# A change to a kernel

A Trainium2 kernel in raw Bass. Each change is traced through the code before it is run; then its result is given, and at the end why.

## The inputs

From the reference program:

~~~python
kernel_name = 'mk_seq_preln_d1_jaxref_r8_b95a69'
~~~

The reference program's inputs, by name, type and shape:

~~~text
L0_attn_x: float32 [4, 512, 128]
L0_attn_ln_g: float32 [128]
L0_attn_ln_b: float32 [128]
L0_attn_W_in: float32 [128, 512]
L0_attn_conv_w: float32 [256, 4]
L0_attn_conv_b: float32 [256]
L0_attn_W_xp: float32 [256, 40]
L0_attn_W_dt: float32 [8, 256]
L0_attn_b_dt: float32 [256]
L0_attn_A_log: float32 [256, 16]
L0_attn_D_param: float32 [256]
L0_attn_W_out: float32 [256, 128]
L0_attn_res_scale: float32 [1]
L0_ffn_t_emb: float32 [4, 128]
L0_ffn_sw1: float32 [128, 256]
L0_ffn_sb1: float32 [256]
L0_ffn_sw3: float32 [128, 256]
L0_ffn_sb3: float32 [256]
L0_ffn_sw2: float32 [256, 128]
L0_ffn_sb2: float32 [128]
L0_ffn_w1: float32 [8, 128, 128]
L0_ffn_b1: float32 [8, 128]
L0_ffn_w2: float32 [8, 128, 128]
L0_ffn_b2: float32 [8, 128]
~~~

## The kernel

This version passes the check below. Parts that the changes do not touch are left out, as marked.

~~~python
import concourse.bass as bass
from concourse import mybir
from contextlib import ExitStack
SEQS, T, D = 4, 512, 128
E, N, R, TAPS = 256, 16, 8, 4
HALF = 2
CH = T // 128
EXPERTS, CLASS = 8, T // 8
HID = 256
VECS = 2 + 5 * HALF + EXPERTS
VECS1 = 2 + 2 * HALF
EPS = 1e-5
KEEP = T + TAPS - 1
PAIRS = N // 2
WARM = 10
# ... lines 16 to 59 stand in the diff
    "POOL": [("fac2", 3), ("x1b", 3)],
    "SP": [("store", 2), ("store", 3)],
}
SPARE = ("g0", "g1", "eu0", "eu1", "fo")
TAKES = {"u0a": ["u0"], "u1a": ["u1"], "fo0": ["fo"],
# ... lines 65 to 70 stand in the diff
        yield ("unit", u)
# ... lines 72 to 80 stand in the diff
             if item[0] in steps and (item[0] != "tr1" or item[1] in VIA_RING) for name in steps[item[0]]]
    names = [(name, b) for name, b in names if b < SEQS - 1 or name not in spare]
    return {name: u for u, name in enumerate(names)}
# ... lines 84 to 88 left out
def build(nc, x, ln_g, ln_b, W_in, conv_w, conv_b, W_xp, W_dt, b_dt, A_log, D_param, W_out, res_scale,
# ... lines 90 to 94 left out
    with ExitStack() as ctx:
        def sb(name, shape, dt=f32):
            return ctx.enter_context(nc.sbuf_tensor(name, shape, dt))
        def ps(name, shape):
            return ctx.enter_context(nc.psum_tensor(name, shape, f32))
        def sem(name):
            return ctx.enter_context(nc.semaphore(name))
        ident = sb("ident", [128, 128])
        vec_rows, vec_rows2 = sb("vec_rows", [VECS1, 128]), sb("vec_rows2", [VECS - VECS1, 128])
        cols = sb("cols", [128, VECS])
        g_col, b_col = cols[:, 0:1], cols[:, 1:2]
        cb_col, dtb_col, d_col, sb1_col, sb3_col = (cols[:, 2 + 2 * i:4 + 2 * i] for i in range(5))
# ... lines 107 to 112 left out
        a_log, a_exp, a_neg = sb("a_log", [128, HALF, N]), sb("a_exp", [128, HALF, N]), sb("a_neg", [128, HALF, N])
        w_out = sb("w_out", [128, HALF, D])
        rs_col = sb("rs_col", [128, 1])
# ... lines 116 to 123 stand in the diff
        mv1, mv2 = sb("mv1", [128, SEQS, CH, 2]), sb("mv2", [128, SEQS, CH, 2])
        both, inv1, scale_r, shift_r, inv2 = (
            sb(n, [128, SEQS, CH]) for n in ("both", "inv1", "scale_r", "shift_r", "inv2"))
        shift2, k_eps = sb("shift2", [128, SEQS, CH]), sb("k_eps", [128, SEQS, CH])
# ... lines 128 to 139 stand in the diff
        x1, x1b = sb("x1", [128, CH, D]), sb("x1b", [128, CH, D])
        xn2, xT = sb("xn2", [128, CH, D]), sb("xT", [128, T])
        hs1 = sb("hs1", [128, HALF, T])
        he = sb("he", [128, EXPERTS, 2 * CLASS])
        xn = [hs1[:, b].rearrange("p (c d) -> p c d", c=CH) for b in range(2)]
        xn += [he[:, CH * b:CH * b + CH] for b in range(2)]
        fo = hs1[:, 0]
        res = sb("res", [128, 2, CH, D])
        yacc = ps("yacc", [128, T])
        h = ps("h", [128, 2, T])
        decay = [ps(f"decay{i}", [128, T]) for i in range(DECAYS)]
        bank = [ps(f"bank{i}", [128, T]) for i in range(BANKS)]
        spare = {"g0": h[:, 0], "g1": h[:, 1], "eu0": decay[0], "eu1": decay[1], "fo": decay[2]}
        x_in = [sem(f"x_in{b}") for b in range(SEQS)]
        in_vecs, in_vecs2, in_w_in, in_w_mid, in_w_scan, in_w_ffn = (
# ... lines 155 to 170 stand in the diff
            sem(n) for n in ("decay_ok", "drive_ok", "scan_ok", "hc_ok", "hcp_ok", "yacc_ok"))
        yd_ok, yg_ok, x1_ok, x1b_ok, xn2_ok, xT_ok = (sem(n) for n in ("yd_ok", "yg_ok", "x1_ok", "x1b_ok", "xn2_ok", "xT_ok"))
# ... lines 173 to 198 stand in the diff
                eng.wait_ge(e2h_ok, 1)
            if b >= 1:
# ... lines 201 to 215 stand in the diff
            return b, hf, p
        block = ctx.enter_context(nc.Block())
        @block.sync
# ... lines 219 to 225 stand in the diff
                                 conv_w.rearrange("e k -> (e k)").partition_broadcast(128)).then_inc(in_w_in, 16)
            for i, vec in enumerate((D_param, sb1, sb3, b1)):
                src = vec if len(vec.shape) == 2 else vec.rearrange("(h p) -> h p", p=128)
                sp.dma_start(vec_rows2[2 * i:2 * i + src.shape[0], :], src).then_inc(in_vecs2, 16)
            sp.dma_start(bias_rows[0:EXPERTS, :], b2).then_inc(in_w_ffn, 16)
            sp.dma_start(bias_rows[EXPERTS:EXPERTS + 1, :], sb2.rearrange("(o d) -> o d", o=1)).then_inc(in_w_ffn, 16)
            sp.dma_start(route_sb[:, :, :], route).then_inc(in_w_ffn, 16)
            sp.dma_start(w_out[:, :, :], W_out.rearrange("(h p) d -> p h d", p=128)).then_inc(in_w_ffn, 16)
            sp.dma_start(w_s1[:, :], sw1).then_inc(in_w_ffn, 16)
            sp.dma_start(w_s3[:, :], sw3).then_inc(in_w_ffn, 16)
            sp.dma_start(w_s2[:, :, :], sw2.rearrange("(h p) d -> p h d", p=128)).then_inc(in_w_ffn, 16)
            sp.dma_start(w_e1[:, :, :], w1.rearrange("e c h -> c e h")).then_inc(in_w_ffn, 16)
            sp.dma_start(w_e2, w2.rearrange("e h c -> h e c")).then_inc(in_w_ffn, 16)
            sp.dma_start(rs_col[:, :], res_scale.partition_broadcast(128)).then_inc(in_w_ffn, 16)
            def load_bc(b, p):
# ... lines 241 to 247 stand in the diff
            for item in order("SP"):
                if item[0] == "unit":
                    b, hf, p = parts(item[1])
                    if hf == 1 and b < SEQS - 1:
                        load_bc(b + 1, p)
                if item[0] == "bc_out":
                    b = item[1]
                    sp.wait_ge(small_ok, b + 1)
                    sp.dma_start(bc_scratch[b].rearrange("n k t -> (n k) t"), small[0:ROW_DT, b % 2, :]).then_inc(bc_out, 16)
                    sp.wait_ge(bc_out, 16 * (b + 1))
# ... lines 258 to 260 left out
                if item[0] == "store":
                    b = item[1]
                    sp.wait_ge(res_ok, b + 1)
# ... lines 264 to 266 left out
            for i in range(2):
                sp.wait_ge(stored[i], 32 * (SEQS // 2))
        @block.gpsimd
        def _(pool):
            chain, tt = [0], nc.gpsimd.tensor_tensor
            def link(ins):
                chain[0] += 1
                ins.then_inc(pool_chain, 1)
                pool.wait_ge(pool_chain, chain[0])
            pool.dma_start(xp_in[:, :, :], W_xp.rearrange("(h p) r -> p h r", p=128)).then_inc(in_w_mid, 16)
            pool.dma_start(w_dt[ROW_DT:ROWS, :], W_dt).then_inc(in_w_mid, 16)
            pool.dma_start(a_log[:, :, :], A_log.rearrange("(h p) n -> p h n", p=128)).then_inc(in_w_scan, 16)
# ... lines 279 to 285 stand in the diff
                                    pattern=[[-1, 128]], channel_multiplier=1).then_inc(const_ok, 1)
            nc.gpsimd.memset(xnT[:, :, 0:TAPS - 1], 0.0).then_inc(pad_ok, 1)
            def unit(g):
                b, hf, p = parts(g)
                if p == 0:
                    pool.wait_ge(wdt_ok, 2 * b + hf + 1)
                if hf == 0:
                    pool.wait_ge(bcbc_in[p], 16 * (b + 1))
# ... lines 294 to 307 stand in the diff
                if s == "unit":
                    g = item[1]
                    if g == 0:
# ... lines 311 to 317 stand in the diff
                    if g >= 1 and on_pool(g - 1):
                        c_multiply(g - 1)
                    if g + LEAD < UNITS:
                        unit(g + LEAD)
                elif s == "fac1":
                    seqs = slice(0, 1) if b == 0 else slice(1, SEQS)
                    pool.wait_ge(var1_ok, 2 * seqs.stop)
                    tt(out=both[:, seqs, :], in0=both[:, seqs, :], in1=k_mhalf[:, seqs, :], op=ALU.pow).then_inc(fac1_ok, 1)
                elif s == "facr":
                    link(tt(out=inv1[:, :, :], in0=inv1[:, :, :], in1=k_mhalf[:, :, :], op=ALU.pow))
# ... lines 328 to 335 stand in the diff
                    pool.wait_ge(mv2_ok, CH * (b + 1))
                    link(tt(out=inv2[:, b, :], in0=mv2[:, b, :, 1], in1=k_eps[:, b, :], op=ALU.add))
                    link(tt(out=inv2[:, b, :], in0=inv2[:, b, :], in1=k_mhalf[:, b, :], op=ALU.pow))
                    link(tt(out=shift2[:, b, :], in0=inv2[:, b, :], in1=mv2[:, b, :, 0], op=ALU.mult))
                    tt(out=shift2[:, b, :], in0=shift2[:, b, :], in1=k_mone[:, b, :], op=ALU.mult).then_inc(fac2_ok, 1)
                elif s == "x1b":
                    if b == 0:
# ... lines 343 to 349 stand in the diff
            for i, vec in enumerate((ln_g, ln_b, conv_b, b_dt)):
                row = i if i < 2 else 2 * i - 2
                src = vec.rearrange("(h p) -> h p", p=128)
                act.dma_start(vec_rows[row:row + src.shape[0], :], src).then_inc(in_vecs, 16)
            def full(step, b):
                act.wait_ge(filled, FILLED[step, b] + 1)
                if (step, b) not in USES:
                    return spare[step], None
                u = USES[step, b]
                return bank[u % BANKS], u % BANKS
# ... lines 360 to 367 stand in the diff
                n = 2 * p + k
                if p == 0:
# ... lines 370 to 376 stand in the diff
                    act.wait_ge(yd_ok, 2 * (b - 1))
                fn(u2[:, b % 2, hf], m[:, :], ACT.Silu, bias=cb_col[:, hf:hf + 1]).then_inc(u2_ok, 1)
                act.wait_ge(u2_ok, 2 * b + hf + 1)
                act.sem_inc(freed[k], 1)
            def silu_z(hf, b):
# ... lines 382 to 389 stand in the diff
                    g = item[1]
                    if g == 0:
                        act.wait_ge(aneg_ok, 1)
                        for r in range(DECAYS):
                            decay_row(r)
# ... lines 395 to 404 stand in the diff
                elif s == "gelu":
                    nc.scalar.preload_act_table_set("gelu_and_others")
                elif s == "cols":
                    m, k = full(s, b)
                    fn(cols[:, 0:VECS1], m[:, 0:VECS1], ACT.Identity).then_inc(cols_ok, 1)
                    act.wait_ge(cols_ok, 1)
                    act.sem_inc(freed[k], 1)
# ... lines 412 to 430 stand in the diff
                    act.wait_ge(facr_ok, 1)
                    act.wait_ge(xn_ok, b + 1)
                    for c in range(CH):
                        fn(xin[:, b, c, :], xin[:, b, c, :], ACT.Identity, scale=scale_r[:, b, c:c + 1],
# ... lines 435 to 471 stand in the diff
                        act.wait_ge(xT_ok, b)
                    for c in range(CH):
                        fn(xn2[:, c, :], x1[:, c, :], ACT.Identity, scale=inv2[:, b, c:c + 1],
                           bias=shift2[:, b, c:c + 1]).then_inc(xn2_ok, 1)
                elif s == "tr2":
                    m, k = full(s, b)
                    fn(xT[:, :], m[:, :], ACT.Identity).then_inc(xT_ok, 1)
# ... lines 479 to 492 stand in the diff
                            e = 4 * part + i
# ... lines 494 to 500 stand in the diff
                    m, k = full(s, b)
                    fn(fo[:, :], m[:, :], ACT.Identity).then_inc(fo_ok, 1)
                    act.wait_ge(fo_ok, b + 1)
                    free(k)
        @block.tensor
# ... lines 506 to 512 stand in the diff
                u = USES[step, b]
                if u >= BANKS:
                    pe.wait_ge(freed[u % BANKS], u // BANKS)
                return bank[u % BANKS]
            def taken(step, b):
                return bank[USES[step, b] % BANKS] if (step, b) in USES else spare[step]
# ... lines 519 to 525 stand in the diff
                    pe.wait_ge(yd_ok, 2 * b + hf)
# ... lines 527 to 542 stand in the diff
                        mm(yacc[:, 0:128], ident[:, :], ident[:, :], start=True, stop=True)
                elif s == "cols":
                    pe.wait_ge(in_vecs, 16 * 4)
                    nc.tensor.transpose(take(s, b)[:, 0:VECS1], vec_rows[:, :], ident[0:VECS1, 0:VECS1]).then_inc(filled, 1)
                elif s == "cols2":
                    pe.wait_ge(in_vecs2, 16 * 4)
                    rows = VECS - VECS1
                    nc.tensor.transpose(take(s, b)[:, 0:rows], vec_rows2[:, :], ident[0:rows, 0:rows]).then_inc(filled, 1)
# ... lines 551 to 559 stand in the diff
                    for c in range(CH):
                        ins = nc.tensor.transpose(m[:, c * 128:(c + 1) * 128], xn[b][:, c, :], ident[:, :])
                    ins.then_inc(filled if b in VIA_RING else early_ok, 1)
                elif s in ("u0a", "u0b", "u1a", "u1b"):
                    hf = int(s[1])
                    m = take(s[:2], b) if s[2] == "a" else taken(s[:2], b)
                    if s == "u0a":
                        if b == 0:
                            pe.wait_ge(pad_ok, 1)
                        pe.wait_ge(xnT_ok, b + 1)
                    for k in ((0, 1) if s[2] == "a" else (2, 3)):
                        if b == 0 and hf == 0:
                            pe.wait_ge(conv_ok, k + 1)
                        ins = mm(m[:, :], w_conv[:, k, hf * 128:(hf + 1) * 128], xnT[:, b, k:k + T],
                                 start=(k == 0), stop=(k == TAPS - 1))
                    if s[2] == "b":
                        ins.then_inc(filled, 1)
# ... lines 577 to 581 left out
                elif s == "xd":
# ... lines 583 to 586 left out
                    for hf in range(HALF):
                        ins = mm(m[0:ROWS, :], w_xp[:, hf, :], u2[:, b % 2, hf], start=(hf == 0), stop=(hf == 1))
# ... lines 589 to 595 left out
                elif s == "wo":
                    m = take(s, b)
                    pe.wait_ge(yg_ok, 2 * (b + 1))
                    for c in range(CH):
                        for hf in range(HALF):
                            ins = mm(m[:, c * D:(c + 1) * D], yg[:, hf, c * 128:(c + 1) * 128], w_out[:, hf, :],
                                     start=(hf == 0), stop=(hf == 1))
                    ins.then_inc(filled, 1)
                elif s == "tr2":
                    m = take(s, b)
                    pe.wait_ge(xn2_ok, CH * (b + 1))
                    for c in range(CH):
                        ins = nc.tensor.transpose(m[:, c * 128:(c + 1) * 128], xn2[:, c, :], ident[:, :])
# ... lines 609 to 615 left out
                elif s in ("eu0", "eu1"):
                    m = take(s, b)
                    for i in range(4):
                        e = 4 * int(s[2]) + i
                        ins = mm(m[:, i * 128:(i + 1) * 128].rearrange("p (k i) -> p k i", k=2), w_e1[:, e, :],
# ... lines 621 to 627 left out
                elif s in ("fo1", "fo2"):
# ... lines 629 to 633 left out
                    for e in range(4 * part - 4, 4 * part):
                        ins = mm(by_class(m[:, :])[:, classes_of(e), :], w_e2h[:, e, :],
# ... lines 636 to 638 left out
                elif s == "bt":
                    m = take(s, b)
                    pe.wait_ge(fo_ok, b + 1)
                    for c in range(CH):
                        ins = nc.tensor.transpose(m[:, c * 128:(c + 1) * 128], fo[:, c * 128:(c + 1) * 128], ident[:, :])
                    ins.then_inc(filled, 1)
        @block.vector
        def _(dve):
            v = nc.vector
            def full(step, b):
                dve.wait_ge(filled, FILLED[step, b] + 1)
                if (step, b) not in USES:
                    return spare[step], None
                u = USES[step, b]
                return bank[u % BANKS], u % BANKS
            def free(k):
                if k is not None:
                    dve.sem_inc(freed[k], 1)
            def stats(src, stat, mv, stat_ok, mv_ok, b):
                for c in range(CH):
                    v.bn_stats(out=stat[:, b, c, :], in_=src[:, c, :]).then_inc(stat_ok, 1)
                for c in range(CH):
                    dve.wait_ge(stat_ok, CH * b + c + 1)
                    v.bn_aggr(out=mv[:, b, c, :], in_=stat[:, b, c, :]).then_inc(mv_ok, 1)
                dve.wait_ge(mv_ok, CH * (b + 1))
            for item in order("DVE"):
                s, b = item[0], item[1]
# ... lines 666 to 674 stand in the diff
                        dve.wait_ge(decay_ok, r + 1)
                        if g == 0:
                            dve.wait_ge(drive_ok, k + 1)
                        v.tensor_tensor_scan((h_sb if on_pool(g) else h)[:, k], decay[r % DECAYS][:, :], drive[:, g % DRIVES, k], 0.0,
                                             ALU.mult, ALU.add).then_inc(scan_ok, 1)
                    if on_pool(g):
                        continue
# ... lines 682 to 695 stand in the diff
                    stats(xin[:, b], stat1, mv1, stat1_ok, mv1_ok, b)
                    v.tensor_scalar(both[:, b, :], mv1[:, b, :, 1], 1.0 + EPS, EPS * EPS, ALU.mult, ALU.add).then_inc(var1_ok, 1)
                    v.tensor_scalar(inv1[:, b, :], mv1[:, b, :, 1], EPS, None, ALU.add).then_inc(var1_ok, 1)
                elif s == "w_conv":
                    dve.wait_ge(in_w_in, 32)
                    for k in range(TAPS):
                        v.tensor_tensor(out=w_conv[:, k, :], in0=w_in[:, 0:E], in1=taps[:, :, k],
                                        op=ALU.mult).then_inc(conv_ok, 1)
                elif s == "w_xp":
                    dve.wait_ge(in_w_mid, 32)
                    for hf in range(HALF):
                        rows = w_xp[:, hf, 0:ROW_DT].rearrange("p (n k) -> p n k", k=2)
                        v.tensor_copy(rows[:, :, 0], xp_in[:, hf, R:R + N]).then_inc(xpw_ok, 1)
                        v.tensor_copy(rows[:, :, 1], xp_in[:, hf, R + N:R + 2 * N]).then_inc(xpw_ok, 1)
                        v.tensor_copy(w_xp[:, hf, ROW_DT:ROWS], xp_in[:, hf, 0:R]).then_inc(xpw_ok, 1)
                elif s == "a_neg":
# ... lines 712 to 717 stand in the diff
                    dve.sem_inc(freed[k], 1)
                elif s == "xn":
                    dve.wait_ge(fac1_ok, min(b, 1) + 1)
                    for c in range(CH):
                        ins = v.tensor_scalar(xn[b][:, c, :], xin[:, b, c, :], mv1[:, b, c, 0:1], both[:, b, c:c + 1],
                                              ALU.subtract, ALU.mult)
                    ins.then_inc(xn_ok, 1)
# ... lines 725 to 733 stand in the diff
                        dve.wait_ge(xT_ok, b)
                    for c in range(CH):
                        v.tensor_scalar(xn2[:, c, :], x1[:, c, :], mv2[:, b, c, 0:1], inv2[:, b, c:c + 1],
# ... lines 737 to 752 stand in the diff
                    dve.wait_ge(yacc_ok, PAIRS * (q + 1))
                    if b == 0:
# ... lines 755 to 764 stand in the diff
                elif s == "wo":
                    m, k = full(s, b)
                    dve.wait_ge(xres_ok, CH * (b + 1))
                    if b >= 1:
                        dve.wait_ge(xn2_ok, CH * b)
                        dve.wait_ge(x1b_ok, b)
                    v.scalar_tensor_tensor(out=x1[:, :, :].rearrange("p c d -> p (c d)"), in0=m[:, :], scalar=rs_col[:, :],
                                           in1=xin[:, b].rearrange("p c d -> p (c d)"),
                                           op0=ALU.mult, op1=ALU.add).then_inc(x1_ok, 1)
                    dve.wait_ge(x1_ok, b + 1)
                    dve.sem_inc(freed[k], 1)
                elif s == "ln2":
                    stats(x1, stat2, mv2, stat2_ok, mv2_ok, b)
                elif s in ("g0", "g1"):
# ... lines 779 to 781 left out
                    v.scalar_tensor_tensor(out=hs1[:, hf], in0=m[:, :], scalar=sb3_col[:, hf:hf + 1], in1=hs1[:, hf],
                                           op0=ALU.add, op1=ALU.mult).then_inc(hs_ok, 1)
# ... lines 784 to 799 left out
def kernel(**inputs):
# ... lines 801 to 811 left out
    for j in range(8):
        at = slice(64 * (j % 2), 64 * (j % 2) + 64)
# ... lines 814 to 822 left out
~~~

## The check

Each version is built for the chip and then run in the instruction-level simulator with its race detector on. The run must end, and the outputs must be finite and agree with the reference within bounds. A version can fail by a data race, a semaphore race, a deadlock, NaN or inf, wrong values, a read of memory that it has not written, or a refusal by the build. The simulator fills memory that was never written with NaN and refuses most reads of bytes that still belong to an earlier tile.

## Change 1, to the kernel above

~~~diff
--- before.py
+++ after.py
@@ -16,44 +16,43 @@
 UNITS = SEQS * N
 DECAYS, DRIVES, HCS, BANKS = 3, 3, 3, 2
 LEAD = 2
-ON_POOL = (2, 6)
+ON_POOL = (1, 5)
 VIA_RING = (0, 2, 3)
 ROW_DT, ROWS = 2 * N, 2 * N + R
 FIRST = {
     "PE": [("warm", 0), ("cols", 0), ("tr1", 0), ("u0a", 0), ("u0b", 0), ("u1a", 0), ("u1b", 0), ("xd", 0),
-           ("tr1", 1), ("dt0", 0), ("dt1", 0), ("u0a", 1)],
-    "ACT": [("cols", 0), ("tr1", 0), ("a_exp", 0), ("u0", 0), ("u1", 0), ("log_exp", 0), ("xd", 0), ("relu0", 0),
-            ("exp0", 0), ("ln0", 0)],
+           ("tr1", 1), ("dt0", 0)],
+    "ACT": [("cols", 0), ("tr1", 0), ("a_exp", 0), ("u0", 0), ("u1", 0), ("soft", 0), ("xd", 0), ("sp0", 0), ("exp", 0)],
     "DVE": [("ln1", 0), ("xn", 0), ("w_conv", 0), ("w_xp", 0), ("ln1", 1), ("ln1", 2), ("ln1", 3), ("a_neg", 0),
-            ("xn", 1), ("xn", 2), ("xn", 3), ("tr1", 1), ("soft", 0)],
+            ("xn", 1), ("xn", 2), ("xn", 3), ("tr1", 1), ("wdt0", 0)],
     "POOL": [("fac1", 0), ("fac1", 1), ("facr", 0)],
     "SP": [("bc_out", 0)],
 }
 EARLY = {
-    "PE": {3: [("z0", 0), ("z1", 0)], 4: [("cols2", 0)], 5: [("tr1", 2)], 8: [("tr1", 3)], 10: [("bias", 0)]},
+    "PE": {0: [("dt1", 0)], 5: [("cols2", 0)], 6: [("tr1", 2)], 8: [("tr1", 3)], 10: [("bias", 0)],
+           11: [("z0", 0), ("z1", 0)]},
     "DVE": {5: [("cols2", 0)], 11: [("bias", 0)]},
-    "ACT": {1: [("xres", 0)], 2: [("xres", 1)], 6: [("tr1", 2)], 9: [("tr1", 3)], 12: [("xres", 2)], 13: [("xres", 3)]},
-    "POOL": {}, "SP": {},
+    "ACT": {1: [("sp1", 0)], 6: [("tr1", 2)], 8: [("tr1", 3), ("xres", 0)], 10: [("xres", 1)], 11: [("z", 0)],
+            13: [("xres", 2)], 14: [("xres", 3)]},
+    "POOL": {2: [("wdt1", 0)], 13: [("gate0", 0)]}, "SP": {},
 }
 PROJ = {
-    "PE": {-1: ["u0a"], 0: ["u0b"], 1: ["u1a"], 2: ["u1b"], 3: ["z0", "z1"], 5: ["xd"], 6: ["dt0"], 14: ["dt1"]},
-    "ACT": {3: ["uz"], 5: ["xd"], 7: ["relu0"], 8: ["exp0", "ln0"], 9: ["one0"], 15: ["relu1"], 16: ["exp1", "ln1"],
-            17: ["one1"]},
+    "PE": {0: ["u0a"], 1: ["u0b"], 2: ["u1a"], 3: ["u1b"], 4: ["xd"], 7: ["z0", "z1"], 9: ["dt0", "dt1"]},
+    "ACT": {3: ["u"], 4: ["xd"], 7: ["z"], 9: ["sp"]},
     "DVE": {},
-    "POOL": {10: ["cor0"], 11: ["sum0"], 12: ["dt0"], 13: ["wdt0"], 18: ["cor1"], 19: ["sum1"], 20: ["dt1"], 21: ["wdt1"]},
-    "SP": {7: ["bc_out"]},
+    "POOL": {10: ["wdt0"], 12: ["wdt1"]},
+    "SP": {5: ["bc_out"]},
 }
-PROJ_0 = {"ACT": {16: ["relu1", "exp1", "ln1"], 17: ["one1"]}, "POOL": PROJ["POOL"], "PE": {}, "DVE": {}, "SP": {}}
 FFN = {
-    "PE": {4: ["wo"], 8: ["tr2"], 9: ["s0", "s1"], 10: ["g0"], 11: ["g1"], 12: ["eu0", "eu1"], 13: ["fo0"],
-           14: ["fo1", "fo2"], 20: ["bt"]},
-    "ACT": {7: ["xn2"], 8: ["tr2"], 9: ["s"], 13: ["eu"], 15: ["fo"]},
-    "DVE": {-8: ["y0"], 0: ["y1"], 5: ["wo", "ln2"], 11: ["g0"], 12: ["g1"], 21: ["bt"]},
-    "POOL": {-7: ["gate0"], 1: ["gate1"], 6: ["fac2"], 9: ["x1b"]},
+    "PE": {5: ["wo"], 9: ["tr2"], 11: ["s0", "s1"], 12: ["g0", "g1"], 13: ["eu0", "eu1"], 14: ["fo0"],
+           15: ["fo1", "fo2"], 20: ["bt"]},
+    "ACT": {7: ["xn2"], 9: ["tr2"], 11: ["s"], 13: ["eu"], 15: ["fo"]},
+    "DVE": {-8: ["y0"], 0: ["y1"], 5: ["wo", "ln2"], 12: ["g0", "g1"], 21: ["bt"]},
+    "POOL": {-7: ["gate0"], 1: ["gate1"], 6: ["fac2"], 8: ["x1b"]},
     "SP": {21: ["store"]},
 }
 LAST = {
-    "PE": [("acc", 3), ("bt", 2), ("wo", 3), ("tr2", 3), ("s0", 3), ("s1", 3), ("eu0", 3), ("eu1", 3), ("g0", 3),
+    "PE": [("acc", 3), ("bt", 2), ("wo", 3), ("hot", 24), ("tr2", 3), ("s0", 3), ("s1", 3), ("eu0", 3), ("eu1", 3), ("g0", 3),
            ("g1", 3), ("fo0", 3), ("fo1", 3), ("fo2", 3), ("bt", 3)],
     "ACT": [("silu", 3), ("tr2", 3), ("s", 3), ("gelu", 3), ("eu", 3), ("fo", 3), ("store", 3)],
     "DVE": [("y1", 3), ("gate1", 3), ("wo", 3), ("ln2", 3), ("bt", 2), ("xn2", 3), ("g0", 3), ("g1", 3), ("bt", 3)],
@@ -65,6 +64,15 @@
          **{s: [s] for s in ("cols", "cols2", "bias", "tr1", "z0", "z1", "xd", "dt0", "dt1", "wo", "tr2", "s0", "s1", "g0",
                              "g1", "eu0", "eu1", "bt")}}
 FILLS = {"u0b": ["u0"], "u1b": ["u1"], "fo2": ["fo"], **{s: v for s, v in TAKES.items() if s not in ("u0a", "u1a", "fo0")}}
+def on_pool(g):
+    return g % PAIRS in ON_POOL
+def multiplied(g):
+    return sum(on_pool(i) == on_pool(g) for i in range(g + 1))
+def added_after(g):
+    if on_pool(g):
+        return []
+    return [g, g - 1] if g % PAIRS and on_pool(g - 1) else [g]
+TURN = {g: i for i, g in enumerate(a for g in range(UNITS) for a in added_after(g))}
 def order(engine):
     yield from FIRST[engine]
     for u in range(UNITS):
@@ -72,9 +80,9 @@
         yield from EARLY[engine].get(u, [])
         for c in range(SEQS):
             at = u - N * (c - 1)
-            yield from ((s, c) for s in (PROJ if c else PROJ_0)[engine].get(at, []) if at >= 0 or c > 1)
+            yield from ((s, c) for s in PROJ[engine].get(at, []) if c >= 1)
         for c in range(SEQS):
-            yield from ((s, c) for s in FFN[engine].get(u - N * (c + 1), []))
+            yield from ((s, c) for s in FFN[engine].get(u - N * (c + 1), []) if (s, c) != ("gate0", 0))
     yield from LAST[engine]
 def numbers(steps, spare=()):
     names = [(name, item[1]) for item in order("PE")
@@ -116,8 +124,8 @@
         w_s1, w_s3, w_s2 = sb("w_s1", [128, HID]), sb("w_s3", [128, HID]), sb("w_s2", [128, HALF, D])
         w_e1, w_e2h = sb("w_e1", [128, EXPERTS, 128]), sb("w_e2h", [128, EXPERTS, 128])
         bias_rows, route_sb = sb("bias_rows", [EXPERTS + 1, D]), sb("route_sb", [EXPERTS + 1, CH, 128])
-        bias_tok = sb("bias_tok", [128, CH, D])
-        minus_one = sb("minus_one", [128, 1])
+        route_i = sb("route_i", [EXPERTS + 1, CLASS // 4, 8])
+        bias_tok = sb("bias_tok", [128, D])
         k_mhalf, k_one, k_mone = (sb(n, [128, SEQS, CH]) for n in ("k_mhalf", "k_one", "k_mone"))
         xin = sb("xin", [128, SEQS, CH, D])
         stat1, stat2 = sb("stat1", [128, SEQS, CH, 6]), sb("stat2", [128, SEQS, CH, 6])
@@ -128,12 +136,11 @@
         xnT = sb("xnT", [128, SEQS, KEEP])
         u2, gz = sb("u2", [128, 2, HALF, T]), sb("gz", [128, 2, HALF, T])
         small = sb("small", [ROWS, 2, T])
-        bexp, brelu, bln, bcor = (sb(n, [128, T]) for n in ("bexp", "brelu", "bln", "bcor"))
-        dt, wdt = sb("dt", [128, HALF, T]), sb("wdt", [128, HALF, T])
+        dt, wdt = sb("dt", [128, 2, HALF, T]), sb("wdt", [128, 2, HALF, T])
         bcbc = sb("bcbc", [128, N, 2, T])
         drive = sb("drive", [128, DRIVES, 2, T])
         hc = sb("hc", [128, HCS, 2, T])
-        h_sb = sb("h_sb", [128, 2, T])
+        h_sb, hcp = (sb(n, [128, 2, T]) for n in ("h_sb", "hcp")) if ON_POOL else (None, None)
         yd, yg = sb("yd", [128, HALF, T]), sb("yg", [128, HALF, T])
         taps = yd[:, :, :].rearrange("p h t -> p (h t)").rearrange("p (e k) -> p e k", k=TAPS)
         w_e2 = yg[:, :, :].rearrange("p h t -> p (h t)").rearrange("p (e c) -> p e c", e=EXPERTS)
@@ -155,16 +162,14 @@
             sem(n) for n in ("in_vecs", "in_vecs2", "in_w_in", "in_w_mid", "in_w_scan", "in_w_ffn"))
         const_ok, pad_ok, conv_ok, xpw_ok = (sem(n) for n in ("const_ok", "pad_ok", "conv_ok", "xpw_ok"))
         a_ok, aneg_ok, e2h_ok, bias_ok, cols_ok = (sem(n) for n in ("a_ok", "aneg_ok", "e2h_ok", "bias_ok", "cols_ok"))
-        cols2_ok, early_ok = sem("cols2_ok"), sem("early_ok")
-        stat1_ok, mv1_ok, fac1_ok, facr_ok, stat2_ok, mv2_ok, fac2_ok, var1_ok, one_ok = (
-            sem(n) for n in ("stat1_ok", "mv1_ok", "fac1_ok", "facr_ok", "stat2_ok", "mv2_ok", "fac2_ok", "var1_ok",
-                             "one_ok"))
+        cols2_ok, early_ok, route_ok = sem("cols2_ok"), sem("early_ok"), sem("route_ok")
+        stat1_ok, mv1_ok, fac1_ok, facr_ok, stat2_ok, mv2_ok, fac2_ok, var1_ok = (
+            sem(n) for n in ("stat1_ok", "mv1_ok", "fac1_ok", "facr_ok", "stat2_ok", "mv2_ok", "fac2_ok", "var1_ok"))
         pool_chain = sem("pool_chain")
         xn_ok, xres_ok, xnT_ok, u2_ok = (sem(n) for n in ("xn_ok", "xres_ok", "xnT_ok", "u2_ok"))
         small_ok, bc_out = sem("small_ok"), sem("bc_out")
         bcbc_in = [sem(f"bcbc_in{i}") for i in range(PAIRS)]
-        babs_ok, brelu_ok, bexp_ok, bln_ok = (sem(n) for n in ("babs_ok", "brelu_ok", "bexp_ok", "bln_ok"))
-        bcor_ok, bcor2_ok, bsum_ok, dt_ok, wdt_ok = (sem(n) for n in ("bcor_ok", "bcor2_ok", "bsum_ok", "dt_ok", "wdt_ok"))
+        dt_ok, wdt_ok = sem("dt_ok"), sem("wdt_ok")
         filled = sem("filled")
         freed = [sem(f"freed{i}") for i in range(BANKS)]
         decay_ok, drive_ok, scan_ok, hc_ok, hcp_ok, yacc_ok = (
@@ -173,26 +178,13 @@
         hs1_ok, hs_ok, he_ok, fo_ok, res_ok = (sem(n) for n in ("hs1_ok", "hs_ok", "he_ok", "fo_ok", "res_ok"))
         stored = [sem(f"stored{i}") for i in range(2)]
         def tokens(v):
-            return v.rearrange("(i c jj) d -> jj i c d", c=CH, jj=2)
-        def softplus_end(eng, on, s, b, hf):
-            q = 2 * b + hf
-            if s == "cor":
-                eng.wait_ge(one_ok, q)
-                on.tensor_tensor(out=bcor[:, :], in0=bexp[:, :], in1=bcor[:, :], op=ALU.subtract).then_inc(bcor2_ok, 1)
-            elif s == "sum":
-                eng.wait_ge(bcor2_ok, q + 1)
-                eng.wait_ge(brelu_ok, q + 1)
-                on.tensor_tensor(out=brelu[:, :], in0=brelu[:, :], in1=bcor[:, :], op=ALU.add).then_inc(bsum_ok, 1)
-            elif s == "dt":
-                eng.wait_ge(bln_ok, q + 1)
-                eng.wait_ge(bsum_ok, q + 1)
-                if q >= 2:
-                    eng.wait_ge(decay_ok, N * (q - 1))
-                on.tensor_tensor(out=dt[:, hf], in0=bln[:, :], in1=brelu[:, :], op=ALU.add).then_inc(dt_ok, 1)
-            else:
-                eng.wait_ge(dt_ok, q + 1)
-                eng.wait_ge(u2_ok, 2 * (b + 1))
-                on.tensor_tensor(out=wdt[:, hf], in0=dt[:, hf], in1=u2[:, b % 2, hf], op=ALU.mult).then_inc(wdt_ok, 1)
+            return v.rearrange("(c p) d -> p c d", c=CH)
+        def weigh(eng, on, b, hf):
+            eng.wait_ge(dt_ok, 2 * b + hf + 1)
+            eng.wait_ge(u2_ok, 2 * (b + 1))
+            if b >= 2:
+                eng.wait_ge(scan_ok, 2 * (N * (b - 2) + PAIRS * (hf + 1)))
+            on.tensor_tensor(out=wdt[:, b % 2, hf], in0=dt[:, b % 2, hf], in1=u2[:, b % 2, hf], op=ALU.mult).then_inc(wdt_ok, 1)
         def gate(eng, on, b, hf):
             eng.wait_ge(yd_ok, 2 * b + hf + 1)
             if b == 0:
@@ -201,15 +193,12 @@
                 eng.wait_ge(x1_ok, b)
             on.tensor_tensor(out=yg[:, hf, :], in0=yd[:, hf, :], in1=gz[:, b % 2, hf], op=ALU.mult).then_inc(yg_ok, 1)
         def store(eng, b, jj):
-            eng.dma_start(tokens(out[b])[jj], res[64 * jj:64 * jj + 64, b % 2]).then_inc(stored[b % 2], 16)
+            at = slice(64 * jj, 64 * jj + 64)
+            eng.dma_start(tokens(out[b])[at], res[at, b % 2]).then_inc(stored[b % 2], 16)
         def drives(g):
             return g + 2
-        def on_pool(g):
-            return g % PAIRS in ON_POOL
-        def multiplied(g):
-            return sum(on_pool(i) == on_pool(g) for i in range(g + 1))
-        def wait_hc(eng, g):
-            eng.wait_ge(hcp_ok if on_pool(g) else hc_ok, multiplied(g))
+        def product(g):
+            return hcp if on_pool(g) else hc[:, (multiplied(g) - 1) % HCS]
         def parts(g):
             b, n = divmod(g, N)
             hf, p = divmod(n, PAIRS)
@@ -219,7 +208,7 @@
         def _(sp):
             for b in range(SEQS):
                 for jj in range(2):
-                    sp.dma_start(xin[64 * jj:64 * jj + 64, b], tokens(x[b])[jj]).then_inc(x_in[b], 16)
+                    sp.dma_start(xin[64 * jj:64 * jj + 64, b], tokens(x[b])[64 * jj:64 * jj + 64]).then_inc(x_in[b], 16)
                 if b == 0:
                     sp.dma_start(w_in[:, :], W_in).then_inc(in_w_in, 16)
                     sp.dma_start(taps.rearrange("p e k -> p (e k)"),
@@ -241,7 +230,7 @@
                 if b >= 1:
                     g = N * (b - 1) + PAIRS + p
                     sp.wait_ge(drive_ok, drives(g))
-                    wait_hc(sp, g)
+                    sp.wait_ge(hcp_ok if on_pool(g) else hc_ok, multiplied(g))
                 sp.dma_start(bcbc[:, 2 * p:2 * p + 2].rearrange("p n k t -> p (n k t)"),
                              bc_scratch[b, 2 * p:2 * p + 2].rearrange("n k t -> (n k t)").partition_broadcast(128))\
                   .then_inc(bcbc_in[p], 16)
@@ -279,7 +268,6 @@
             nc.gpsimd.memset(k_mhalf[:, :, :], -0.5)
             nc.gpsimd.memset(k_one[:, :, :], 1.0)
             nc.gpsimd.memset(k_mone[:, :, :], -1.0)
-            nc.gpsimd.memset(minus_one[:, :], -1.0)
             nc.gpsimd.memset(k_eps[:, :, :], EPS)
             link(nc.gpsimd.memset(ident[:, :], 0.0))
             nc.gpsimd.affine_select(out=ident[:, :], in_=ident[:, :], compare_op=ALU.not_equal, fill=1.0, base=0,
@@ -294,14 +282,15 @@
                 if g >= DRIVES:
                     pool.wait_ge(scan_ok, 2 * (g - DRIVES + 1))
                 nc.gpsimd.tensor_tensor(out=drive[:, g % DRIVES],
-                                        in0=wdt[:, hf].unsqueeze(1).broadcast_to([128, 2, T]),
+                                        in0=wdt[:, b % 2, hf].unsqueeze(1).broadcast_to([128, 2, T]),
                                         in1=bcbc[:, 2 * p:2 * p + 2, 0, :], op=ALU.mult).then_inc(drive_ok, 1)
             def c_multiply(g):
                 p = parts(g)[2]
                 pool.wait_ge(scan_ok, 2 * (g + 1))
-                if g >= HCS:
-                    pool.wait_ge(yacc_ok, g - HCS + 1)
-                nc.gpsimd.tensor_tensor(out=hc[:, g % HCS], in0=h_sb[:, :, :], in1=bcbc[:, 2 * p:2 * p + 2, 1, :],
+                if multiplied(g) > 1:
+                    before = max(i for i in range(g) if on_pool(i))
+                    pool.wait_ge(yacc_ok, TURN[before] + 1)
+                nc.gpsimd.tensor_tensor(out=hcp[:, :, :], in0=h_sb[:, :, :], in1=bcbc[:, 2 * p:2 * p + 2, 1, :],
                                         op=ALU.mult).then_inc(hcp_ok, 1)
             for item in order("POOL"):
                 s, b = item[0], item[1]
@@ -311,7 +300,7 @@
                         pool.wait_ge(bcbc_in[0], 16)
                         pool.wait_ge(wdt_ok, 1)
                         for k in range(2):
-                            nc.gpsimd.tensor_tensor(out=drive[:, 0, k], in0=wdt[:, 0], in1=bcbc[:, k, 0, :],
+                            nc.gpsimd.tensor_tensor(out=drive[:, 0, k], in0=wdt[:, 0, 0], in1=bcbc[:, k, 0, :],
                                                     op=ALU.mult).then_inc(drive_ok, 1)
                         for ahead in range(1, LEAD):
                             unit(ahead)
@@ -328,8 +317,8 @@
                     tt(out=scale_r[:, :, :], in0=inv1[:, :, :], in1=k_one[:, :, :], op=ALU.add)
                     link(tt(out=shift_r[:, :, :], in0=inv1[:, :, :], in1=mv1[:, :, :, 0], op=ALU.mult))
                     tt(out=shift_r[:, :, :], in0=shift_r[:, :, :], in1=k_mone[:, :, :], op=ALU.mult).then_inc(facr_ok, 1)
-                elif s in ("cor0", "cor1", "sum0", "sum1", "dt0", "dt1", "wdt0", "wdt1"):
-                    softplus_end(pool, nc.gpsimd, s[:-1], b, int(s[-1]))
+                elif s in ("wdt0", "wdt1"):
+                    weigh(pool, nc.gpsimd, b, int(s[-1]))
                 elif s in ("gate0", "gate1"):
                     gate(pool, nc.gpsimd, b, int(s[-1]))
                 elif s == "fac2":
@@ -343,7 +332,7 @@
                         pool.wait_ge(bias_ok, 1)
                     if b >= 1:
                         pool.wait_ge(res_ok, b)
-                    tt(out=x1b[:, :, :], in0=x1[:, :, :], in1=bias_tok[:, :, :], op=ALU.add).then_inc(x1b_ok, 1)
+                    tt(out=x1b[:, :, :], in0=x1[:, :, :], in1=bias_tok[:, :].unsqueeze(1).broadcast_to([128, CH, D]), op=ALU.add).then_inc(x1b_ok, 1)
         @block.scalar
         def _(act):
             fn = nc.scalar.activation
@@ -360,8 +349,8 @@
             def free(k):
                 if k is not None:
                     act.sem_inc(freed[k], 1)
-            def log_exp():
-                nc.scalar.preload_act_table_set("natural_log_exp_and_others")
+            def exp_set():
+                nc.scalar.preload_act_table_set("exp_and_others")
             def decay_row(r):
                 g, k = divmod(r, 2)
                 b, hf, p = parts(g)
@@ -370,7 +359,7 @@
                     act.wait_ge(dt_ok, 2 * b + hf + 1)
                 if r >= DECAYS:
                     act.wait_ge(scan_ok, r - DECAYS + 1)
-                fn(decay[r % DECAYS][:, :], dt[:, hf, :], ACT.Exp, scale=a_neg[:, hf, n:n + 1]).then_inc(decay_ok, 1)
+                fn(decay[r % DECAYS][:, :], dt[:, b % 2, hf, :], ACT.Exp, scale=a_neg[:, hf, n:n + 1]).then_inc(decay_ok, 1)
             def silu_u(hf, b):
                 m, k = full(f"u{hf}", b)
                 if b >= 2:
@@ -382,8 +371,16 @@
                 m, k = full(f"z{hf}", b)
                 if b >= 2:
                     act.wait_ge(yg_ok, 2 * (b - 1))
-                fn(gz[:, b % 2, hf].rearrange("p (j i) -> p j i", j=8),
-                   m[:, :].rearrange("p (i j) -> p j i", j=8), ACT.Silu).then_inc(freed[k], 1)
+                fn(gz[:, b % 2, hf], m[:, :], ACT.Silu).then_inc(freed[k], 1)
+            def softplus(hf, b):
+                m, k = full(f"dt{hf}", b)
+                fn(dt[:, b % 2, hf], m[:, :], ACT.Softplus, bias=dtb_col[:, hf:hf + 1]).then_inc(dt_ok, 1)
+                act.wait_ge(dt_ok, 2 * b + hf + 1)
+                act.sem_inc(freed[k], 1)
+            def silu_set():
+                nc.scalar.preload_act_table_set("silu_and_others")
+            def softplus_set():
+                nc.scalar.preload_act_table_set("softplus")
             for item in order("ACT"):
                 s, b = item[0], item[1]
                 if s == "unit":
@@ -395,10 +392,12 @@
                     for r in range(2 * g + DECAYS, 2 * g + 2 + DECAYS):
                         if r < 2 * UNITS:
                             decay_row(r)
-                elif s == "log_exp":
-                    log_exp()
+                elif s == "exp":
+                    exp_set()
+                elif s == "soft":
+                    softplus_set()
                 elif s == "silu":
-                    nc.scalar.preload_act_table_set("silu_and_others")
+                    silu_set()
                 elif s == "store":
                     act.wait_ge(res_ok, b + 1)
                     store(act, b, 1)
@@ -412,19 +411,11 @@
                 elif s == "a_exp":
                     act.wait_ge(in_w_scan, 16)
                     fn(a_exp[:, :, :], a_log[:, :, :], ACT.Exp).then_inc(a_ok, 1)
-                elif s in ("one0", "one1"):
-                    q = 2 * b + int(s[-1])
-                    act.wait_ge(bsum_ok, q)
-                    fn(bcor[:, :], bexp[:, :], ACT.Identity, bias=1.0).then_inc(bcor_ok, 1)
-                    act.wait_ge(bcor_ok, q + 1)
-                    fn(bcor[:, :], bcor[:, :], ACT.Identity, bias=minus_one[:, :]).then_inc(one_ok, 1)
                 elif s == "tr1":
                     m, k = full("tr1", b)
                     if b > 0:
                         act.wait_ge(xnT_ok, b)
-                    fn(xnT[:, b, TAPS - 1:].rearrange("p (i j) -> p j i", j=8),
-                       m[:, :].rearrange("p (j i) -> p j i", j=8), ACT.Identity,
-                       scale=g_col, bias=b_col).then_inc(xnT_ok, 1)
+                    fn(xnT[:, b, TAPS - 1:], m[:, :], ACT.Identity, scale=g_col, bias=b_col).then_inc(xnT_ok, 1)
                     act.wait_ge(xnT_ok, b + 1)
                     act.sem_inc(freed[k], 1)
                 elif s == "xres":
@@ -435,37 +426,29 @@
                            bias=shift_r[:, b, c:c + 1]).then_inc(xres_ok, 1)
                 elif s in ("u0", "u1"):
                     silu_u(int(s[1]), b)
-                elif s == "uz":
+                elif s == "u":
+                    silu_set()
                     for hf in range(HALF):
                         silu_u(hf, b)
-                    for c in ((0, 1) if b == 1 else (b,)):
-                        for hf in range(HALF):
-                            silu_z(hf, c)
-                    log_exp()
+                    exp_set()
+                elif s == "z":
+                    silu_set()
+                    for hf in range(HALF):
+                        silu_z(hf, b)
+                    exp_set()
+                elif s == "sp0":
+                    softplus(0, b)
+                elif s in ("sp1", "sp"):
+                    softplus_set()
+                    for hf in range(HALF):
+                        if s == "sp" or hf == 1:
+                            softplus(hf, b)
+                    exp_set()
                 elif s == "xd":
                     m, k = full(s, b)
                     fn(small[:, b % 2], m[0:ROWS, :], ACT.Identity).then_inc(small_ok, 1)
                     act.wait_ge(small_ok, b + 1)
                     act.sem_inc(freed[k], 1)
-                elif s in ("relu0", "relu1"):
-                    hf = int(s[-1])
-                    q = 2 * b + hf
-                    m, k = full(f"dt{hf}", b)
-                    if q >= 1:
-                        act.wait_ge(bcor2_ok, q)
-                        act.wait_ge(dt_ok, q)
-                    fn(bexp[:, :], m[:, :], ACT.Abs, bias=dtb_col[:, hf:hf + 1]).then_inc(babs_ok, 1)
-                    fn(brelu[:, :], m[:, :], ACT.Relu, bias=dtb_col[:, hf:hf + 1]).then_inc(brelu_ok, 1)
-                    act.wait_ge(brelu_ok, q + 1)
-                    act.sem_inc(freed[k], 1)
-                elif s in ("exp0", "exp1"):
-                    q = 2 * b + int(s[-1])
-                    act.wait_ge(babs_ok, q + 1)
-                    fn(bexp[:, :], bexp[:, :], ACT.Exp, scale=-1.0).then_inc(bexp_ok, 1)
-                elif s in ("ln0", "ln1"):
-                    q = 2 * b + int(s[-1])
-                    act.wait_ge(bexp_ok, q + 1)
-                    fn(bln[:, :], bexp[:, :], ACT.Ln, bias=1.0).then_inc(bln_ok, 1)
                 elif s == "xn2":
                     act.wait_ge(fac2_ok, b + 1)
                     if b >= 1:
@@ -479,14 +462,18 @@
                     act.wait_ge(xT_ok, b + 1)
                     act.sem_inc(freed[k], 1)
                 elif s == "s":
+                    if b < SEQS - 1:
+                        silu_set()
                     for hf in range(HALF):
                         m, k = full(f"s{hf}", b)
                         fn(hs1[:, hf], m[:, :], ACT.Silu, bias=sb1_col[:, hf:hf + 1]).then_inc(hs1_ok, 1)
                         if hf == 1 and b < SEQS - 1:
-                            log_exp()
+                            exp_set()
                         act.wait_ge(hs1_ok, 2 * b + hf + 1)
                         act.sem_inc(freed[k], 1)
                 elif s == "eu":
+                    if b < SEQS - 1:
+                        nc.scalar.preload_act_table_set("gelu_and_others")
                     for part in range(2):
                         m, k = full(f"eu{part}", b)
                         for i in range(4):
@@ -494,7 +481,7 @@
                             ins = fn(he[:, e, :], m[:, i * 128:(i + 1) * 128], ACT.Gelu, bias=b1_col[:, e:e + 1])
                         ins.then_inc(he_ok, 1)
                         if part == 1 and b < SEQS - 1:
-                            log_exp()
+                            exp_set()
                         act.wait_ge(he_ok, 2 * b + part + 1)
                         free(k)
                 elif s == "fo":
@@ -506,7 +493,7 @@
         def _(pe):
             mm = nc.tensor.matmul
             def by_class(v):
-                return v.rearrange("p (j i) -> p j i", j=8)
+                return v.rearrange("p (i j) -> p j i", j=8)
             def take(step, b):
                 if (step, b) not in USES:
                     return spare[step]
@@ -519,7 +506,7 @@
             def accumulate(g):
                 b, hf, p = parts(g)
                 if g < UNITS - 1:
-                    wait_hc(pe, g)
+                    pe.wait_ge(hcp_ok if on_pool(g) else hc_ok, multiplied(g))
                 if g == 0:
                     pe.wait_ge(xnT_ok, 2)
                 elif p == 0:
@@ -527,16 +514,21 @@
                 for k in range(2):
                     if g == UNITS - 1:
                         pe.wait_ge(hc_ok, multiplied(g) + k)
-                    ins = mm(yacc[:, :], ident[:, :], hc[:, g % HCS, k], start=(p == 0 and k == 0),
-                             stop=(p == PAIRS - 1 and k == 1))
+                    ins = mm(yacc[:, :], ident[:, :], product(g)[:, k], start=(p == 0 and k == 0),
+                             stop=(TURN[g] % PAIRS == PAIRS - 1 and k == 1))
                 ins.then_inc(yacc_ok, 1)
             for item in order("PE"):
                 s, b = item[0], item[1]
                 if s == "unit":
                     if item[1] >= 1:
-                        accumulate(item[1] - 1)
+                        for g in added_after(item[1] - 1):
+                            accumulate(g)
                 elif s == "acc":
-                    accumulate(UNITS - 1)
+                    for g in added_after(UNITS - 1):
+                        accumulate(g)
+                elif s == "hot":
+                    for i in range(b):
+                        mm(yacc[:, 0:128], ident[:, :], ident[:, :], start=True, stop=True)
                 elif s == "warm":
                     pe.wait_ge(const_ok, 1)
                     for i in range(WARM):
@@ -551,9 +543,9 @@
                 elif s == "bias":
                     pe.wait_ge(in_w_ffn, 16 * 10)
                     m = take(s, b)
-                    for c in range(CH):
-                        ins = mm(m[:, c * D:(c + 1) * D], route_sb[:, c, :], bias_rows[:, :], start=True, stop=True)
-                    ins.then_inc(filled, 1)
+                    pe.wait_ge(route_ok, 1)
+                    mm(m[:, 0:D], route_i[:, :, :].rearrange("e i j -> e (i j)"), bias_rows[:, :],
+                       start=True, stop=True).then_inc(filled, 1)
                 elif s == "tr1":
                     m = take(s, b) if b in VIA_RING else yacc
                     pe.wait_ge(xn_ok, b + 1)
@@ -666,9 +658,9 @@
                 if s == "unit":
                     g = item[1]
                     b, hf, p = parts(g)
+                    if multiplied(g) > 1:
+                        dve.wait_ge(hcp_ok if on_pool(g) else hc_ok, multiplied(g) - 1)
                     if g > 0:
-                        if multiplied(g) > 1:
-                            dve.wait_ge(hcp_ok if on_pool(g) else hc_ok, multiplied(g) - 1)
                         dve.wait_ge(drive_ok, drives(g))
                     for k in range(2):
                         r = 2 * g + k
@@ -682,14 +674,15 @@
                     dve.wait_ge(scan_ok, 2 * g + 2)
                     if hf == 0:
                         dve.wait_ge(bcbc_in[p], 16 * (b + 1))
-                    if g >= HCS:
-                        dve.wait_ge(yacc_ok, g - HCS + 1)
+                    if multiplied(g) > HCS:
+                        before = max(i for i in range(g) if not on_pool(i) and multiplied(i) == multiplied(g) - HCS)
+                        dve.wait_ge(yacc_ok, TURN[before] + 1)
                     if g == UNITS - 1:
                         for k in range(2):
-                            v.tensor_tensor(out=hc[:, g % HCS, k], in0=h[:, k], in1=bcbc[:, 2 * p + k, 1, :],
+                            v.tensor_tensor(out=product(g)[:, k], in0=h[:, k], in1=bcbc[:, 2 * p + k, 1, :],
                                             op=ALU.mult).then_inc(hc_ok, 1)
                     else:
-                        v.tensor_tensor(out=hc[:, g % HCS], in0=h[:, :, :], in1=bcbc[:, 2 * p:2 * p + 2, 1, :],
+                        v.tensor_tensor(out=product(g), in0=h[:, :, :], in1=bcbc[:, 2 * p:2 * p + 2, 1, :],
                                         op=ALU.mult).then_inc(hc_ok, 1)
                 elif s == "ln1":
                     dve.wait_ge(x_in[b], 32)
@@ -712,6 +705,10 @@
                     dve.wait_ge(a_ok, 1)
                     v.tensor_scalar(a_neg[:, :, :], a_exp[:, :, :], -1.0, None, ALU.mult).then_inc(aneg_ok, 1)
                 elif s == "cols2":
+                    dve.wait_ge(in_w_ffn, 16 * 10)
+                    v.tensor_copy(route_i[:, :, :],
+                                  route_sb[:, :, :].rearrange("e c (jj i) -> e i (c jj)", jj=2)[:, 0:CLASS // 4, :])\
+                     .then_inc(route_ok, 1)
                     m, k = full(s, b)
                     v.tensor_copy(cols[:, VECS1:VECS], m[:, 0:VECS - VECS1]).then_inc(cols2_ok, 1)
                     dve.wait_ge(cols2_ok, 1)
@@ -725,9 +722,7 @@
                 elif s == "tr1":
                     dve.wait_ge(cols_ok, 1)
                     dve.wait_ge(early_ok, b)
-                    v.tensor_scalar(xnT[:, b, TAPS - 1:].rearrange("p (i j) -> p j i", j=8),
-                                    yacc[:, :].rearrange("p (j i) -> p j i", j=8), g_col, b_col,
-                                    ALU.mult, ALU.add).then_inc(xnT_ok, 1)
+                    v.tensor_scalar(xnT[:, b, TAPS - 1:], yacc[:, :], g_col, b_col, ALU.mult, ALU.add).then_inc(xnT_ok, 1)
                 elif s == "xn2":
                     dve.wait_ge(fac2_ok, b + 1)
                     if b >= 1:
@@ -737,16 +732,12 @@
                                         ALU.subtract, ALU.mult).then_inc(xn2_ok, 1)
                 elif s == "bias":
                     m, k = full(s, b)
-                    v.tensor_copy(bias_tok[:, :, :].rearrange("p c d -> p (c d)"), m[:, :]).then_inc(bias_ok, 1)
+                    v.tensor_copy(bias_tok[:, :], m[:, 0:D]).then_inc(bias_ok, 1)
                     dve.wait_ge(bias_ok, 1)
                     dve.sem_inc(freed[k], 1)
                     v.tensor_scalar(w_e2h[:, :, :], w_e2, 0.5, None, ALU.mult).then_inc(e2h_ok, 1)
-                elif s == "soft":
-                    dve.wait_ge(bexp_ok, 1)
-                    v.tensor_scalar(bcor[:, :], bexp[:, :], 1.0, 1.0, ALU.add, ALU.subtract).then_inc(bcor_ok, 1)
-                    dve.wait_ge(bcor_ok, 1)
-                    for step in ("cor", "sum", "dt", "wdt"):
-                        softplus_end(dve, v, step, 0, 0)
+                elif s == "wdt0":
+                    weigh(dve, v, b, 0)
                 elif s in ("y0", "y1"):
                     hf = int(s[-1])
                     q = 2 * b + hf
@@ -755,10 +746,7 @@
                         dve.wait_ge(cols2_ok, 1)
                     if q >= 2:
                         dve.wait_ge(yg_ok, q - 1)
-                    v.scalar_tensor_tensor(out=yd[:, hf].rearrange("p (j i) -> p j i", j=8),
-                                           in0=u2[:, b % 2, hf].rearrange("p (i j) -> p j i", j=8),
-                                           scalar=d_col[:, hf:hf + 1],
-                                           in1=yacc[:, :].rearrange("p (i j) -> p j i", j=8),
+                    v.scalar_tensor_tensor(out=yd[:, hf], in0=u2[:, b % 2, hf], scalar=d_col[:, hf:hf + 1], in1=yacc[:, :],
                                            op0=ALU.mult, op1=ALU.add).then_inc(yd_ok, 1)
                 elif s == "gate1":
                     gate(dve, v, b, 1)
~~~

### Trace

1. Diff in order:
 - `ON_POOL` (2,6) becomes (1,5). Schedules: `dt1` and `sp1` of sequence 0 move after units 0 and 1. `z` of sequence 0 goes to PE/ACT unit 11 and `gate0` of sequence 0 to POOL unit 13. `hot` is new.
 - `TURN`/`added_after` give a new order of sums into `yacc`.
 - `route_i` [9,16,8] is new, and `bias_tok` becomes [128,D].
 - The `bexp`/`brelu`/`bln`/`bcor` softplus chain goes. `dt` and `wdt` gain a two-deep dimension, and `hcp` is new.
 - `tokens` becomes `(c p)`, and `by_class` becomes `(i j)`.
 - `hc` is indexed by `(multiplied(g) - 1) % HCS`, with waits on `TURN`.
 - Table loads are split into silu, softplus, exp and gelu.

2. Sum order. Units 0..7 give [0],[],[2,1],[3],[4],[],[6,5],[7], so TURN is 0→0, 2→1, 1→2, 3→3, 4→4, 6→5, 5→6, 7→7. `start` falls on p=0, first in its group, and `stop` on TURN%8==7, which is g=7. The last unit, 63, is p=7 and closes its group alike. The `yacc_ok` count of 8 per half therefore still means a complete sum.

3. Does a product buffer get overwritten early? DVE units run 0,2,3,4,6,7. Unit 4 is the fourth product, slot 0, with before=0 and `wait_ge(yacc_ok, 1)`. Unit 6 has before=2 and waits 2. Pool unit 5 rewrites `hcp` after `TURN[1]+1` = 3, the third sum, which is the sum of unit 1. Scans wait for `multiplied(g) - 1` on the semaphore of their own buffer, covering `h` and `h_sb`. At the end, unit 63 waits for `hc_ok` per half. These close.

4. Ring uses from unit 0: dt1(0)=6, u0(1)=7, u1(1)=8, xd(1)=9, cols2=10, tr1(2)=11, z0(1)=12, z1(1)=13, tr1(3)=14, dt0(1)=15, dt1(1)=16, bias=17, z0(0)=18, z1(0)=19. ACT frees 6 after its unit 1, whose row 6 needs `scan_ok` 4 from DVE unit 1. PE needs that bank only after its unit 2. Use 10 is freed by DVE after unit 5. At PE units 7 to 9 the sums wait for products of earlier units, and that of g=8 also for `yd_ok` 1. No cycle shows.

5. `hot` writes `yacc` after `("wo", 3)`, which waits `yg_ok` 8. Both gates wait `yd_ok`, so the last read of `yacc` is done. Closed.

6. Token layout. Old column c*128+jj*64+i held token 8i+2c+jj; the new column t holds token t, and class t%8 is picked by `(i j) -> j i`. `route_i` column i*8+(2c+jj) takes the route of that class. A block of 128 tokens starts at class 0, so one `bias_tok` serves all four. `route_i` is written by DVE after ten ffn loads and `route_ok` guards PE. Values agree.

7. `dt` and `wdt` buffers. `weigh` for b=2, hf=0 waits `scan_ok` 2*8=16, the scans of units 0..7, which finished with the drives from wdt[0,0]. `dt[0]` is rewritten by ACT for b=2 at unit 25, after ACT's own decay rows of sequence 0. Pool's reads of it at unit 2, and DVE's before that, precede drives whose scans those rows waited for. Closed.

8. Who orders `gz` before `gate0` of sequence 0? `silu_z` signals only `.then_inc(freed[k], 1)`. `gate` waits `yd_ok`, and for b=0 `e2h_ok`; nothing on `gz` or `freed`. The order has to come through other waits. Before the change, `uz` stood at ACT unit 3 and the gate at POOL unit 9, so scans after unit 3 proved it.

9. Count it now. ACT at unit g issues rows 2g+3 and 2g+4, so unit 11 issues rows 25 and 26, then `("z", 0)`; row 27 belongs to unit 12. The first signal that proves z is decay row 27, consumed by scan 27 of unit 13, which means `scan_ok` 28. POOL at unit 13 runs `unit(15)`, which waits `2 * (15 - 3 + 1)` = 26. Scans 0..25 prove rows 0..25 only. `c_multiply(12)` does not exist, since 12%8=4. `c_multiply(13)`, which waits `scan_ok` 28, comes at POOL unit 14, after the gate.

10. Other routes into POOL: `yd_ok` 1 comes from DVE `y0` after unit 8. `e2h_ok` comes from DVE `bias` after unit 11, which waits for use 17, while z0(0) is use 18. `wdt1` of sequence 1 at POOL unit 12 waits `dt_ok` 4 from ACT unit 9. `c_multiply(9)` waits `yacc_ok` 7. DVE scan 25 itself waits `decay_ok` 26, `drive_ok` 14 and `hc_ok`. None reaches the ACT write of `gz[:, 0, 0]`. The Trainium skill's overview states that engines run in parallel and synchronize only through semaphores, so this read and write have no order.

11. Is the read early in time? Scan 25, a drive product of about 2 µs and earlier DVE work come first, while z needs a table load and one activation. The data may well be there, so wrong values or NaN are less certain than the missing order. `gate1` of sequence 0 is at unit 17, well past row 27. For b≥1, z stands at offset 7 and the gate more than a sequence later, which closes.

12. Operands: Softplus reads PSUM and writes SBUF on ACT; the Pool products read only SBUF. Space grows by `dt`/`wdt` 8 KiB and `hcp` 4 KiB, against 8 KiB of removed softplus buffers and 1.5 KiB of `bias_tok`; small. The builder's acceptance of the set name `softplus` is not settled by the lines.

13. Weighing: the sum order, ring and layout close. The uncovered access is POOL's read of `gz[:, 0, 0]` at unit 13, one unit short of the signal that would prove ACT's write. The forecast is a data race on `gz`, found by the race detector even if timing keeps the values right.

Verdict before the run: it fails with a data race (chance of passing: 27 in 100).

### Result

The version failed with a data race.

~~~text
RaceCondition: Single-core race (core 0)
READ(gz) without proper synchronization with prior op WRITE(gz) which is Activation instruction #57, but this READ is only synchronized with Activation instructions through #55.
Prior Instruction I-655 : ACT Activation wait:S[filled]>=19 out=[dt.float32@gz_set:[[2048, 128], [1, 512]]] in=[dt.float32@bank0_set:[[512, 128], [1, 512]], 0, 1, 0] func=ActivationFunctionType.Silu  update:S[freed0]++1
Current Instruction I-265 :  PL TensorTensor wait:S[e2h_ok]>=1 out=[dt.float32@yg_set:[[1024, 128], [1, 512]]] in=[dt.float32@yd_set:[[1024, 128], [1, 512]], dt.float32@gz_set:[[2048, 128], [1, 512]]] op=AluOpType.mult  update:S[yg_ok]++1
~~~

## Trying a fix

Steps 8 and 9 found it: `I-265` is POOL's `gate0` reading `gz`, `I-655` is `z0` of sequence 0, Activation #57, while POOL is covered only through #55. The gate needs `scan_ok` 28, which POOL already waits for at unit 14, so moving its slot supplies the order.

~~~diff
--- before.py
+++ after.py
@@ -35,5 +35,5 @@
     "ACT": {1: [("sp1", 0)], 6: [("tr1", 2)], 8: [("tr1", 3), ("xres", 0)], 10: [("xres", 1)], 11: [("z", 0)],
             13: [("xres", 2)], 14: [("xres", 3)]},
-    "POOL": {2: [("wdt1", 0)], 13: [("gate0", 0)]}, "SP": {},
+    "POOL": {2: [("wdt1", 0)], 14: [("gate0", 0)]}, "SP": {},
 }
 PROJ = {
~~~

At POOL unit 14, `c_multiply(13)` and `unit(16)` both wait for `scan_ok` 28. Scan 27 waited for decay row 27, which ACT issues at unit 12, after both `z` writes of unit 11. The gate still precedes `gate1` at unit 17 and `wo` at unit 21, so counts of `yg_ok` keep their order and no cycle appears. No space changes. The main risk is a later fault that this race hid, in values or buffer reuse. Chance of passing: 80 in 100.

The patched version passed the check.

The run confirms that POOL unit 14 is late enough for the simulator's detector; the patched version was not run on a chip. The patch cures the race, with no added wait. It gives up the slot at unit 13: `gate0` of sequence 0 now stands behind `unit(16)` and `c_multiply(13)`. `gate` still waits on nothing from `silu_z`, so the order stays borrowed, and that is another place to mend.

## Why change 1 failed

A read on one engine is ordered behind a write on another only through a semaphore wait, or a chain of waits over other engines, that proves the write, directly or through a later instruction of the writer's queue. `silu_z` signals only `freed[k]`, on which `gate` never waits, so the order for `gz` is borrowed from decay rows that ACT issues later.

In the passing kernel `uz` at ACT unit 3 wrote `gz`, against the gate at POOL unit 9, and scans after unit 3 proved it.

The code leaves the pair unordered, and the Trainium skill's overview says that engines run in parallel and synchronize only through semaphores. A chip is exposed to a stale read as well, though timing may hide it; not run.

The trace in hindsight. The forecast before the first run was right. Steps 8 to 10 decided it. Recounted, ring use 18, rows 25 and 26 at unit 11, `dt_ok` 4, `yacc_ok` 7 and `hc_ok` all hold.

Step 9 words one point too widely: "The first signal that proves z is decay row 27". The z activation's own `freed[k]` increment comes earlier; row 27 is the first later decay row, and POOL waits on neither before the gate at unit 13.

Step 12's doubt over the set name `softplus` is settled for this check: the build went through, and the patched version passed. Step 11's doubt on timing does not matter to the detector and stays open for a chip.

To carry over. When a schedule change moves a producer later or its reader earlier, and the reader waits on no semaphore from that write, count which of the producer engine's instructions the waits before the read really prove, chains over other engines included, and compare with the write's place in that queue.
